# A change to a kernel

A Trainium2 kernel in raw Bass. Each change is traced through the code before it is run; then its result is given, and at the end why.

## The inputs

From the reference program:

~~~python
kernel_name = 'mk_gnn_resnorm_d2_gnn_r8_2c115c'
~~~

The reference program's inputs, by name, type and shape:

~~~text
x: float32 [12500, 48]
src: int32 [412500]
dst: int32 [412500]
edge_attr_40: float32 [412500, 40]
edge_type_8: int32 [412500]
edge_weight: float32 [412500]
edge_weight1: float32 [412500, 1]
node_type_119: int32 [12500]
node_vec: float32 [12500]
L0_gnn_W1: float32 [48, 40]
L0_gnn_b1: float32 [48]
L0_gnn_W2: float32 [48, 48]
L0_gnn_b2: float32 [48]
L0_gnn_emb: float32 [119, 32]
L0_gnn_adaptW: float32 [32, 32]
L0_gnn_gamma: float32 [48]
L0_gnn_beta: float32 [48]
L1_gnn_weight1: float32 [8, 48, 48]
L1_gnn_weight2: float32 [8, 48, 48]
L1_gnn_bias1: float32 [48]
L1_gnn_bias2: float32 [48]
~~~

## The kernel

This version passes the check below. Parts that the changes do not touch are left out, as marked.

~~~python
from contextlib import ExitStack
import concourse.bass as bass
from concourse import mybir
F32 = mybir.dt.float32
I32 = mybir.dt.int32
I16 = mybir.dt.int16
U8 = mybir.dt.uint8
BF16 = mybir.dt.bfloat16
ALU = mybir.AluOpType
ACT = mybir.ActivationFunctionType
AX = mybir.AxisListType
P = 128
N, H, E, R, Z, G, RELS = 12500, 48, 412500, 40, 119, 32, 8
TILES = 8
GE = TILES * P
NG = 4 * -(-E // (4 * GE))
NODE_TILES = 4
NS = NODE_TILES * P
STEPS = 2 * -(-(N + P) // (2 * NS))
NP = STEPS * NS
PAD_NODE = N
DUMP = NP - P
DW = H + 1 + G
PARTS = 3
WW = PARTS * DW
FG = 4
FP = NG // FG
LOW = 128
HIGH = NP // LOW
BLOCKS = NP // P
MW = H + 1
PI = 3.141592653589793
CUTOFF = 6.0
EPS = 1e-5
def wait_in_loop(eng, c, sem, value):
    eng.wait_ge(sem, value)
    eng.sem_inc(c["waits_passed"], 1)
def ways(eng, c, body):
    windowed = eng.value_load(c["sorted"][0:1, 0:1], min_val=0, max_val=1)
    with eng.If(windowed == 1):
        body(True)
    with eng.Else():
        body(False)
def split(v, step, n, whole, rest, parts):
    v.tensor_copy(parts[0], whole).then_inc(step, 1)
    v.wait_ge(step, n + 1)
    v.tensor_tensor(rest, whole, parts[0], ALU.subtract).then_inc(step, 1)
    v.wait_ge(step, n + 2)
    v.tensor_copy(parts[1], rest).then_inc(step, 1)
    v.wait_ge(step, n + 3)
    v.tensor_tensor(whole, rest, parts[1], ALU.subtract).then_inc(step, 1)
    v.wait_ge(step, n + 4)
    v.tensor_copy(parts[2], whole).then_inc(step, 1)
def prepare_edges(nc, t, c):
    with ExitStack() as ctx:
        def sb(name, shape, dt=F32):
            return ctx.enter_context(nc.sbuf_tensor("pe_" + name, shape, dt))
        def sem(name):
            return ctx.enter_context(nc.semaphore("pe_" + name))
        COLS = [P, NG, TILES]
        ROWS = [FP, FG, GE]
        zeros = sb("zeros", [P, NP // (2 * P) * MW])
        dist = sb("dist", COLS)
        inside = sb("inside", COLS)
# ... lines 65 to 77 left out
        ps_base = ctx.enter_context(nc.psum_tensor("pe_ps_base", [P, 512], F32))
        ps_bad = ctx.enter_context(nc.psum_tensor("pe_ps_bad", [1, 512], F32))
# ... lines 80 to 86 left out
        iotas = sem("iotas")
        zeroed = sem("zeroed")
        dve = sem("dve")
        dist_clamped = sem("dist_clamped")
# ... lines 91 to 99 left out
        base_all = sem("base_all")
        block = ctx.enter_context(nc.Block())
        def rows(flat):
            return flat.rearrange("(q a e) -> q a e", q=FP, a=FG)
        @block.sync
        def _(sp):
            sp.dma_start(row_i[0][:], rows(t["dst_flat"])).then_inc(dst_in, 16)
            sp.dma_start(row_i[1][:], rows(t["src_flat"])).then_inc(src_in, 16)
            sp.dma_start(dist[:], t["dist"]).then_inc(dist_in, 16)
            sp.dma_start(col_i[0][:], t["src"]).then_inc(cols_in, 16)
            sp.dma_start(col_i[1][:], t["rel"]).then_inc(cols_in, 16)
            for dst, src in ((c["w1t"][:], t["w1t"]), (c["b1"][:], t["b1"]), (c["w2b"][0:H, :], t["w2t"]),
                             (c["w2b"][H:H + 1, :], t["b2"]), (c["gamma"][:], t["gamma"].partition_broadcast(P)),
                             (c["beta"][:], t["beta"].partition_broadcast(P)),
                             (c["bias2"][:], t["bias2"].partition_broadcast(P)), (c["wa"][:], t["wa"]),
                             (c["ba"][:], t["ba"])):
                sp.dma_start(dst, src).then_inc(consts_in, 16)
            sp.wait_ge(ids_ready, 1)
            sp.dma_start(t["ids16"].rearrange("(q a) r e -> q a r e", a=FG), ids16[:]).then_inc(out, 16)
            sp.dma_start(t["ids8"].rearrange("(q a) r e -> q a r e", a=FG), ids8[:]).then_inc(out, 16)
            sp.wait_ge(row_ready, 1)
            sp.dma_start(t["row"], col_i[1][:]).then_inc(out, 16)
            sp.wait_ge(pack0_ready, 1)
            sp.dma_start(t["pack0"], pack0[:]).then_inc(pack0_out, 16)
            sp.wait_ge(pack0_out, 16)
            sp.dma_start(col_i[0][:], t["dst"]).then_inc(norm_in, 16)
            sp.dma_start(pack0[:, :, 1, :], t["norm"]).then_inc(norm_in, 16)
            sp.wait_ge(pack1_ready, 1)
            sp.dma_start(t["pack1"], pack0[:]).then_inc(out, 16)
            sp.wait_ge(out, 64)
            sp.wait_ge(consts_in, 16 * 9)
        @block.gpsimd
        def _(pool):
            nc.gpsimd.iota(c["iota_p"][:], pattern=[[0, 1]], base=0, channel_multiplier=1).then_inc(iotas, 1)
            nc.gpsimd.iota(c["iota_row"][:], pattern=[[1, P]], base=0, channel_multiplier=0).then_inc(iotas, 1)
            nc.gpsimd.iota(c["dump"][:], pattern=[[0, 1]], base=DUMP, channel_multiplier=1).then_inc(iotas, 1)
            pool.wait_ge(zeroed, 1)
            for k in range(TILES):
                for half in range(2):
                    pool.dma_start(t["acc0"][k].rearrange("(b p a) f -> b p (a f)", b=2, p=P)[half],
                                   zeros[:]).then_inc(c["acc0_done"][k], 16)
            for k in range(TILES):
                pool.wait_ge(c["acc0_done"][k], 32)
        @block.vector
        def _(v):
            v.memset(zeros[:], 0.0).then_inc(zeroed, 1)
            v.memset(half_pi[:], PI / 2).then_inc(dve, 1)
            v.memset(c["ones"][:], 1.0).then_inc(dve, 1)
# ... lines 148 to 155 left out
            v.tensor_scalar(c["after"][:], c["iota_rowf"][:], c["iota_pf"][:], None, ALU.is_gt).then_inc(dve, 1)
            v.tensor_scalar(c["earlier_mask"][:], c["iota_rowf"][:], c["iota_pf"][:], None, ALU.is_lt)
            v.tensor_scalar(c["ident"][:], c["iota_rowf"][:], c["iota_pf"][:], None, ALU.is_equal).then_inc(dve, 1)
            v.wait_ge(dist_in, 16)
            v.tensor_scalar(inside[:], dist[:], CUTOFF, None, ALU.is_lt).then_inc(dve, 1)
            v.scalar_tensor_tensor(dist[:].rearrange("p g k -> p (g k)"), dist[:].rearrange("p g k -> p (g k)"), -1.0,
                                   dist[:].rearrange("p g k -> p (g k)"), ALU.mult, ALU.max).then_inc(dve, 1)
            v.wait_ge(dve, 12)
            v.tensor_scalar(dist[:], dist[:], CUTOFF, None, ALU.min).then_inc(dist_clamped, 1)
            v.wait_ge(dst_in, 16)
            v.tensor_reduce(top[:], row_i[0][:], AX.X, ALU.max).then_inc(dve, 1)
            v.tensor_reduce(low[:], row_i[0][:], AX.X, ALU.min).then_inc(dve, 1)
            v.tensor_copy(first[:], row_i[0][:, :, 0]).then_inc(dve, 1)
            v.tensor_copy(ids16[:, :, 1, :], row_i[0][:]).then_inc(dve, 1)
            v.wait_ge(dve, 15)
            v.scalar_tensor_tensor(top[:], top[:], float(1 - P), first[:], ALU.add, ALU.subtract).then_inc(dve, 1)
            v.tensor_tensor(low[:], first[:], low[:], ALU.subtract).then_inc(dve, 1)
            v.wait_ge(dve, 18)
            v.tensor_tensor(top[:], top[:], low[:], ALU.max).then_inc(dve, 1)
            v.wait_ge(dve, 19)
            v.tensor_reduce(worst[:], top[:], AX.X, ALU.max).then_inc(dve, 1)
            v.wait_ge(dve, 20)
            v.tensor_scalar(worst[:], worst[:], 0.0, None, ALU.is_gt).then_inc(worst_ready, 1)
            v.wait_ge(src_in, 16)
            v.tensor_copy(ids16[:, :, 0, :], row_i[1][:]).then_inc(dve, 1)
            v.tensor_scalar(row_i[0][:], row_i[1][:], 7, None, ALU.arith_shift_right).then_inc(dve, 1)
            v.wait_ge(dve, 22)
            v.tensor_copy(ids8[:, :, 0, :], row_i[0][:]).then_inc(dve, 1)
            v.wait_ge(dve, 23)
            v.tensor_scalar(row_i[0][:], row_i[1][:], LOW - 1, None, ALU.bitwise_and).then_inc(dve, 1)
            v.wait_ge(dve, 24)
            v.tensor_copy(ids8[:, :, 1, :], row_i[0][:]).then_inc(ids_ready, 1)
            v.wait_ge(cols_in, 32)
            v.tensor_copy(pack0[:, :, 0, :], col_i[0][:]).then_inc(dve, 1)
            v.scalar_tensor_tensor(col_i[1][:].rearrange("p g k -> p (g k)"), col_i[0][:].rearrange("p g k -> p (g k)"),
                                   float(RELS), col_i[1][:].rearrange("p g k -> p (g k)"), ALU.mult, ALU.add)\
             .then_inc(row_ready, 1)
            v.wait_ge(cosine, 1)
            v.tensor_scalar(dist[:], dist[:], 1.0, 0.5, ALU.add, ALU.mult).then_inc(dve, 1)
            v.wait_ge(dve, 26)
            v.tensor_tensor(pack0[:, :, 1, :], dist[:], inside[:], ALU.mult).then_inc(pack0_ready, 1)
            v.wait_ge(bad_ready, 1)
            v.tensor_scalar(c["sorted"][:], ps_bad[0:1, 0:1], 0.0, None, ALU.is_equal).then_inc(dve, 1)
            v.wait_ge(norm_in, 32)
            v.tensor_copy(base_f[:], col_i[0][0:1, :, 0]).then_inc(base_ready, 1)
            v.wait_ge(base_ready, 1)
            v.tensor_scalar(col_i[0][:], col_i[0][:], P - 1, None, ALU.bitwise_and).then_inc(dve, 1)
            v.wait_ge(dve, 28)
            v.tensor_copy(pack0[:, :, 0, :], col_i[0][:]).then_inc(pack1_ready, 1)
            v.wait_ge(base_all, 1)
            v.tensor_copy(base_i[:], ps_base[:, 0:NG]).then_inc(dve, 1)
            v.wait_ge(dve, 29)
            v.tensor_scalar(c["block"][:], base_i[0:1, :], 7, None, ALU.arith_shift_right).then_inc(dve, 1)
            v.tensor_scalar(offset_i[:], base_i[:], P - 1, None, ALU.bitwise_and).then_inc(dve, 1)
            v.wait_ge(dve, 31)
            v.tensor_scalar(c["in_first"][:], offset_i[:], c["iota_pf"][:], None, ALU.is_le).then_inc(dve, 1)
            v.tensor_scalar(c["in_next"][:], offset_i[:], c["iota_pf"][:], None, ALU.is_gt).then_inc(dve, 1)
            v.wait_ge(dve, 33)
        @block.scalar
        def _(act):
            act.wait_ge(dve, 1)
            act.wait_ge(dist_clamped, 1)
            act.activation(dist[:], dist[:], ACT.Sin, bias=half_pi[:], scale=-PI / CUTOFF).then_inc(cosine, 1)
        @block.tensor
        def _(pe):
            pe.wait_ge(worst_ready, 1)
            pe.matmul(ps_bad[0:1, 0:1], worst[:], c["ones"][0:FP, 0:1], start=True, stop=True).then_inc(bad_ready, 1)
            pe.wait_ge(base_ready, 1)
            pe.matmul(ps_base[:, 0:NG], c["ones"][0:1, :], base_f[:], start=True, stop=True).then_inc(base_all, 1)
def prepare_nodes(nc, t, c):
    with ExitStack() as ctx:
        def sb(name, shape, dt=F32):
            return ctx.enter_context(nc.sbuf_tensor("pn_" + name, shape, dt))
        def sem(name):
            return ctx.enter_context(nc.semaphore("pn_" + name))
        emb = sb("emb", [Z, G])
        rest_e = sb("rest_e", [Z, G])
        embT = sb("embT", [G, Z])
        adaptT = sb("adaptT", [G, G])
        adapted = sb("adapted", [Z, G])
        z_hl = sb("z_hl", [HIGH, LOW], I32)
        zrow = sb("zrow", [P, 2, NS], I32)
        onehot = sb("onehot", [P, 2, NS])
        row = sb("row", [P, 2, NODE_TILES, DW])
        rest = sb("rest", [P, NODE_TILES, DW])
        parts = sb("parts", [P, 2, NODE_TILES, PARTS, DW], BF16)
        ps_emb = ctx.enter_context(nc.psum_tensor("pn_ps_emb", [P, 512], F32))
        ps_ej = ctx.enter_context(nc.psum_tensor("pn_ps_ej", [P, 2, NODE_TILES, 512 // NODE_TILES], F32))
# ... lines 244 to 251 left out
        parts_out = [sem(f"parts_out{s}") for s in range(2)]
        block = ctx.enter_context(nc.Block())
        def load(sp, n, s):
            sp.dma_start(zrow[:, s, :], t["z"][bass.DynSlice(n * NS, NS)].partition_broadcast(P)).then_inc(nodes_in[s], 16)
            sp.dma_start(row[:, s, :, 0:MW], node_rows(t["x_mult"], n)).then_inc(nodes_in[s], 16)
        def store(sp, i, s):
            wait_in_loop(sp, c, parts_ready, i * 2 + s + 1)
            sp.dma_start(t["window_rows"][bass.DynSlice((i * 2 + s) * NS, NS), :].rearrange("(a p) f -> p a f", p=P),
                         parts[:, s, :, :, :].rearrange("p a r f -> p a (r f)")).then_inc(parts_out[s], 16)
        @block.sync
        def _(sp):
            for dst, src in ((embT[:], t["embT"]), (adaptT[:], t["adaptT"]), (emb[:], t["emb"]),
                             (z_hl[:], t["z"].rearrange("(h l) -> h l", l=LOW))):
                sp.dma_start(dst, src).then_inc(emb_in, 16)
            load(sp, 0, 0)
            load(sp, 1, 1)
            with sp.Fori(0, STEPS // 2 - 1) as i:
                for s in range(2):
                    store(sp, i, s)
                    wait_in_loop(sp, c, parts_out[s], i * 16 + 16)
                    load(sp, i * 2 + s + 2, s)
            for s in range(2):
                store(sp, STEPS // 2 - 1, s)
            for s in range(2):
                sp.wait_ge(parts_out[s], STEPS // 2 * 16)
        @block.vector
        def _(v):
            v.wait_ge(emb_in, 64)
            v.tensor_copy(c["z_table"][:], z_hl[:])
            split(v, step, 0, emb[:], rest_e[:], [c["emb_parts"][:, n, :] for n in range(PARTS)])
            v.wait_ge(adapted_in_psum, 1)
            v.tensor_copy(adapted[:], ps_emb[0:Z, 0:G]).then_inc(adapted_ready, 1)
            with v.Fori(0, STEPS // 2) as i:
                for s in range(2):
                    n = i * 2 + s
                    v.wait_ge(nodes_in[s], i * 32 + 32)
                    v.wait_ge(step, n * 6 + 5)
                    v.tensor_scalar(onehot[:, s, :], zrow[:, s, :], c["iota_pf"][:], None, ALU.is_equal).then_inc(onehot_ready, 1)
                    v.wait_ge(looked_up, n + 1)
                    v.tensor_copy(row[:, s, :, MW:DW], ps_ej[:, s, :, 0:G]).then_inc(step, 1)
                    v.wait_ge(step, n * 6 + 6)
                    split(v, step, n * 6 + 6, row[:, s, :, :], rest[:], [parts[:, s, :, m, :] for m in range(PARTS)])
                    v.wait_ge(step, n * 6 + 11)
                    v.sem_inc(parts_ready, 1)
        @block.tensor
        def _(pe):
            pe.wait_ge(emb_in, 64)
            pe.matmul(ps_emb[0:Z, 0:G], embT[:], adaptT[:], start=True, stop=True).then_inc(adapted_in_psum, 1)
            pe.wait_ge(adapted_ready, 1)
            with pe.Fori(0, STEPS // 2) as i:
                for s in range(2):
                    wait_in_loop(pe, c, onehot_ready, i * 2 + s + 1)
                    for a in range(NODE_TILES):
                        last = pe.matmul(ps_ej[:, s, a, 0:G], onehot[0:Z, s, a * P:(a + 1) * P], adapted[:],
                                         start=True, stop=True)
                    last.then_inc(looked_up, 1)
def one_of_equals(v, c, step, base, key_col, key_row, same, earlier, count, dump_off, index):
    v.tensor_tensor(same, key_row.rearrange("p (t j) -> p t j", t=TILES),
                    key_col.unsqueeze(2).broadcast_to([P, TILES, P]), ALU.is_equal).then_inc(step, 1)
    v.tensor_tensor(dump_off, c["dumpf"][:].broadcast_to([P, TILES]), key_col, ALU.subtract).then_inc(step, 1)
    v.wait_ge(step, base + 1)
    v.tensor_tensor(earlier, same, c["earlier_mask"][:].unsqueeze(1).broadcast_to([P, TILES, P]), ALU.mult).then_inc(step, 1)
    v.wait_ge(step, base + 3)
    v.tensor_reduce(count, earlier, AX.X, ALU.add).then_inc(step, 1)
    v.wait_ge(step, base + 4)
    v.scalar_tensor_tensor(dump_off, count, 0.0, dump_off, ALU.is_gt, ALU.mult).then_inc(step, 1)
    v.wait_ge(step, base + 5)
    return v.tensor_tensor(index, key_col, dump_off, ALU.add)
def layer0_edges(nc, t, c):
    with ExitStack() as ctx:
        def sb(name, shape, dt=F32):
            return ctx.enter_context(nc.sbuf_tensor("e0_" + name, shape, dt))
        def sem(name):
            return ctx.enter_context(nc.semaphore("e0_" + name))
        def ps(name, shape):
            return ctx.enter_context(nc.psum_tensor("e0_" + name, shape, F32))
        HALF = TILES // 2
# ... lines 329 to 343 left out
        before = sb("before", [P, 2, TILES, P], BF16)
# ... lines 345 to 388 left out
        step = sem("step")
        block = ctx.enter_context(nc.Block())
        acc_done = c["acc0_done"]
        def wide(x, n):
            return x.unsqueeze(2).broadcast_to([P, TILES, n])
# ... lines 394 to 410 left out
        def loads(sp, windowed):
            with sp.Fori(0, NG // 2) as i:
                for s in range(2):
                    load(sp, i, s, windowed)
        def scatters_of_all(pool, windowed):
            def gathers(i, s):
                wait_in_loop(pool, c, pack_in[s], i * 32 + 32)
                for k in range(TILES):
                    nc.gpsimd.indirect_dma_start(raw[:, s, k, :], None, t["window_rows"],
                                                 bass.IndirectOffsetOnAxis(ap=dst_col[s][:, k:k + 1], axis=0)).then_inc(gathered[s], 16)
            def scatters(i, s):
                wait_in_loop(pool, c, summed_ready, i * 2 + s + 1)
                for k in range(TILES):
                    wait_in_loop(pool, c, acc_done[k], (i * 2 + s) * 16 + 32)
                    nc.gpsimd.indirect_dma_start(t["acc0"][k], bass.IndirectOffsetOnAxis(ap=index[s][:, k:k + 1], axis=0),
                                                 summed[:, s, k, :], None, compute_op=ALU.add).then_inc(acc_done[k], 16)
            if windowed:
                with pool.Fori(0, NG // 2) as i:
                    scatters(i, 0)
                    scatters(i, 1)
            else:
                gathers(0, 0)
                with pool.Fori(0, NG // 2 - 1) as i:
                    gathers(i, 1)
                    scatters(i, 0)
# ... lines 436 to 440 left out
            for k in range(TILES):
                pool.wait_ge(acc_done[k], NG * 16 + 32)
        def turns(eng, turn):
            turn(0, 0, 0, True)
            turn(1, 1, 0, False)
            with eng.Fori(1, NG // 2) as i:
                turn(i * 2, 0, i, False)
                turn(i * 2 + 1, 1, i, False)
        def act_all(act, windowed):
            def silu(g, s, half):
                act.wait_ge(pre_ready, g * 2 + half + 1)
                act.activation(c["silu"][0:H, s, half * 512:(half + 1) * 512], ps_pre[:], ACT.Silu,
                               bias=c["b1"][:]).then_inc(silu_ready, 1)
            def take_sum(g, s):
                act.wait_ge(sum_ready, g + 1)
                for k in range(TILES):
                    act.wait_ge(acc_done[k], g * 16 + 16)
                act.activation(index[s][:], index_f[:, s, :], ACT.Copy)
                act.activation(summed[:, s, :, :], ps_sum[:, 0:TILES * MW].rearrange("p (t f) -> p t f", t=TILES),
                               ACT.Copy).then_inc(summed_ready, 1)
            def turn(g, s, i, first):
                silu(g, s, 0)
                if not isinstance(g, int) or g >= 2:
                    take_sum(g - 2, s)
                act.wait_ge(same_ready, g + 1)
                act.activation(same_f[:, s, :, :], same[:, s, :, :], ACT.Copy).then_inc(same_f_ready, 1)
                if windowed:
                    act.wait_ge(rows_in_psum, g + 1)
                    act.activation(of_dst[:, s, :, :].rearrange("p (b t) f -> p b t f", b=2),
                                   ps_row[:, :, 0:HALF * DW].rearrange("p b (t f) -> p b t f", t=HALF), ACT.Copy).then_inc(of_dst_ready, 1)
                silu(g, s, 1)
# ... lines 472 to 474 left out
        def pe_all(pe, windowed):
            def pre(g, s, half, first):
                if not (first and half == 0):
                    wait_in_loop(pe, c, silu_ready, g * 2 + half)
                pe.matmul(ps_pre[:], c["w1t"][:], attr[:, s, half * 512:(half + 1) * 512], start=True, stop=True)\
                  .then_inc(pre_ready, 1)
            def emb_of_src(g, s, first):
                wait_in_loop(pe, c, type_ready, g + 1)
                if not first:
                    wait_in_loop(pe, c, emb_used, g)
                for k in range(TILES):
                    for n in range(PARTS):
                        last = pe.matmul(ps_emb[:, k * G:(k + 1) * G], is_type[:, k * P:(k + 1) * P], c["emb_parts"][:, n, :],
                                         start=(n == 0), stop=(n == PARTS - 1))
                last.then_inc(emb_ready, 1)
            def sums(g, s):
                wait_in_loop(pe, c, msg_ready, g + 1)
                wait_in_loop(pe, c, same_f_ready, g + 1)
                if not (isinstance(g, int) and g == 0):
                    wait_in_loop(pe, c, summed_ready, g)
                for k in range(TILES):
                    last = pe.matmul(ps_sum[:, k * MW:(k + 1) * MW], same_f[:, s, k, :], msg[:, s, k, :], start=True, stop=True)
                last.then_inc(sum_ready, 1)
            def turn(g, s, i, first):
# ... lines 499 to 505 left out
                if not first:
                    emb_of_src(g - 1, 1 - s, isinstance(g, int) and g == 1)
                wait_in_loop(pe, c, attr_in[s], i * (32 if windowed else 16) + (32 if windowed else 16))
                pre(g, s, 0, first)
                wait_in_loop(pe, c, z_masked_ready, g + 1)
# ... lines 511 to 543 left out
        def vector_all(v, windowed):
            def embeddings(g, s):
                if windowed:
                    v.wait_ge(of_dst_ready, g + 1)
                else:
                    v.tensor_tensor(of_dst[:, s, :, :], raw[:, s, :, 0:DW], raw[:, s, :, DW:2 * DW], ALU.add).then_inc(c["gather_sums"], 1)
                    v.wait_ge(c["gather_sums"], g * 2 + 1)
# ... lines 551 to 573 left out
            def turn(g, s, i, first):
                v.wait_ge(ids_in[s], i * 48 + 48)
                v.tensor_scalar(is_high[0:HIGH, :], ids8[0:HIGH, s, 0, :], c["iota_pf"][0:HIGH, :], None, ALU.is_equal).then_inc(high_ready, 1)
                v.tensor_tensor(same[:, s, :, :], ids16[:, s, 0, :].rearrange("p (t j) -> p t j", t=TILES), wide(src_early[:, s, :], P),
                                ALU.is_equal).then_inc(same_ready, 1)
                v.wait_ge(z_rows, g + 1)
                v.scalar_tensor_tensor(z_masked[:], ids8[:, s, 1, :], c["iota_pf"][:], ps_z[:], ALU.is_equal, ALU.mult)\
                 .then_inc(z_masked_ready, 1)
                v.wait_ge(same_ready, g + 1)
                v.tensor_tensor(before[:, s, :, :], same[:, s, :, :], c["after"][:].unsqueeze(1).broadcast_to([P, TILES, P]), ALU.mult)\
                 .then_inc(before_ready, 1)
                if windowed:
                    v.tensor_tensor(node_of[:], c["iota_pf"][:], ids16[:, s, 1, 0:1], ALU.add).then_inc(c["node_of_ready"], 1)
                    v.wait_ge(c["node_of_ready"], g + 1)
                    v.tensor_scalar(in_window[:, s, :], ids16[:, s, 1, :], node_of[:], None, ALU.is_equal).then_inc(window_ready, 1)
                    v.wait_ge(window_ready, g + 1)
                v.wait_ge(before_ready, g + 1)
                v.wait_ge(z_masked_ready, g + 1)
                v.sem_inc(ids_free, 1)
                if not first:
                    if isinstance(g, int):
                        j = (g - 1) // 2
                    else:
                        j = i - 1 if s == 0 else i
                    v.wait_ge(pack_in[1 - s], j * (16 if windowed else 32) + (16 if windowed else 32))
                    if not windowed:
                        v.wait_ge(gathered[1 - s], j * 128 + 128)
                    embeddings(g - 1, 1 - s)
                v.wait_ge(z_spread, g + 1)
                v.tensor_scalar(is_type[:], ps_z[0:Z, :], c["iota_pf"][0:Z, :], None, ALU.is_equal).then_inc(type_ready, 1)
                if not first:
                    message(g - 1, 1 - s, (g - 1) * 8)
            v.sem_inc(ids_free, 2)
            v.sem_inc(pack_free, 2)
            turns(v, turn)
            last_in = NG // 2 * (16 if windowed else 32)
            v.wait_ge(pack_in[1], last_in)
            if not windowed:
# ... lines 612 to 615 left out
        def _(sp):
            ways(sp, c, lambda windowed: loads(sp, windowed))
        @block.gpsimd
        def _(pool):
            ways(pool, c, lambda windowed: scatters_of_all(pool, windowed))
        @block.scalar
        def _(act):
            ways(act, c, lambda windowed: act_all(act, windowed))
        @block.tensor
        def _(pe):
            ways(pe, c, lambda windowed: pe_all(pe, windowed))
        @block.vector
        def _(v):
            ways(v, c, lambda windowed: vector_all(v, windowed))
class Steps:
    def __init__(self, sem, each):
        self.sem, self.each, self.n = sem, each, 0
    def then(self, ins):
        ins.then_inc(self.sem, 1)
        self.n += 1
    def wait(self, eng, i):
        eng.wait_ge(self.sem, i * self.each + self.n)
LN_STEPS = 6
def layer_norm(v, c, st, i, y, out, sq, m, rstd, var_ready, root_ready, count):
    before, of = count
# ... lines 641 to 655 left out
def node_rows(ap, i):
    return ap[bass.DynSlice(i * NS, NS), :].rearrange("(a p) f -> p a f", p=P)
def layer0_nodes(nc, t, c):
    with ExitStack() as ctx:
        def sb(name, shape, dt=F32):
            return ctx.enter_context(nc.sbuf_tensor("n0_" + name, shape, dt))
        def sem(name):
            return ctx.enter_context(nc.semaphore("n0_" + name))
# ... lines 664 to 674 left out
        ps_t = ctx.enter_context(nc.psum_tensor("n0_ps_t", [H, 512], F32))
        ps_h1 = ctx.enter_context(nc.psum_tensor("n0_ps_h1", [2 * H, 2, 512], F32))
        ps_h2 = ctx.enter_context(nc.psum_tensor("n0_ps_h2", [P, NODE_TILES, 512], F32))
# ... lines 678 to 689 left out
        wb_in = sem("wb_in")
        block = ctx.enter_context(nc.Block())
        @block.sync
        def _(sp):
            with sp.Fori(0, STEPS) as i:
                for k in range(TILES):
                    sp.dma_start(acc[:, k, :, :], node_rows(t["acc0"][k], i)).then_inc(nodes_in, 16)
                sp.dma_start(x[:], node_rows(t["x"], i)).then_inc(nodes_in, 16)
                wait_in_loop(sp, c, x1_ready, i + 1)
                sp.dma_start(node_rows(t["x1"], i), x1[:]).then_inc(nodes_out, 16)
                wait_in_loop(sp, c, h2_ready, i + 1)
                sp.dma_start(node_rows(t["h2_wide"], i), h2[:]).then_inc(nodes_out, 16)
                wait_in_loop(sp, c, nodes_out, i * 32 + 32)
        @block.vector
        def _(v):
            st = Steps(step, TILES - 1 + 4 + 2 * LN_STEPS + 3)
            wide = [P, NODE_TILES, H]
            v.memset(c["wb"][:], 0.0).then_inc(wb_in, 1)
            with v.Fori(0, STEPS) as i:
                st.n = 0
                v.wait_ge(nodes_in, i * (16 * (TILES + 1)) + 16 * (TILES + 1))
                st.then(v.tensor_tensor(total[:], acc[:, 0, :, :], acc[:, 1, :, :], ALU.add))
                for k in range(2, TILES):
                    st.wait(v, i)
                    st.then(v.tensor_tensor(total[:], total[:], acc[:, k, :, :], ALU.add))
                st.wait(v, i)
                st.then(v.tensor_scalar(m[:], total[:, :, H], 1e-8, None, ALU.max))
                st.wait(v, i)
                st.then(v.reciprocal(m[:], m[:]))
                st.wait(v, i)
                st.then(v.tensor_tensor(y[:], total[:, :, 0:H], m[:].unsqueeze(2).broadcast_to(wide), ALU.mult))
                st.wait(v, i)
                st.then(v.tensor_tensor(y[:], y[:], x[:], ALU.add))
                st.wait(v, i)
                layer_norm(v, c, st, i, y[:], sq[:], sq[:], m[:], rstd[:], var_ready, root_ready, (0, 2))
                st.then(v.tensor_tensor(y[:], sq[:], c["gamma"][:].unsqueeze(1).broadcast_to(wide), ALU.mult))
                st.wait(v, i)
                st.then(v.tensor_tensor(y[:], y[:], c["beta"][:].unsqueeze(1).broadcast_to(wide), ALU.add))
                st.wait(v, i)
                st.then(v.tensor_tensor(y[:], y[:], x[:], ALU.add))
                st.wait(v, i)
                layer_norm(v, c, st, i, y[:], x1[:], sq[:], m[:], rstd[:], var_ready, root_ready, (1, 2))
                v.sem_inc(x1_ready, 1)
                assert st.n == st.each, (st.n, st.each)
                v.wait_ge(x1T_in_psum, i + 1)
                v.tensor_copy(x1T[:], ps_t[:, 0:NS]).then_inc(x1T_ready, 1)
                v.wait_ge(h2_in_psum, i + 1)
                v.tensor_copy(h2[:], ps_h2[:, :, 0:RELS * H]).then_inc(h2_ready, 1)
        @block.scalar
        def _(act):
            act.wait_ge(wb_in, 1)
            for half in range(2):
                act.dma_start(c["wb"][half * H:(half + 1) * H, :, half * H:(half + 1) * H],
                              t["wb"].rearrange("(q b) i o -> b i q o", b=2)[half]).then_inc(c["wb_done"], 16)
            act.wait_ge(c["wb_done"], 32)
            with act.Fori(0, STEPS) as i:
                for n in range(2):
                    act.wait_ge(var_ready, i * 2 + n + 1)
                    act.activation(rstd[:], m[:], ACT.Sqrt, bias=c["eps"][:], scale=1.0 / H).then_inc(root_ready, 1)
                for q in range(RELS // 2):
                    act.wait_ge(h1_in_psum, i * (RELS // 2) + q + 1)
                    act.activation(h1T[:, q, :], ps_h1[:, q % 2, :], ACT.Relu, bias=c["ba"][:]).then_inc(h1_ready, 1)
        @block.tensor
        def _(pe):
            pe.wait_ge(c["wb_done"], 32)
            with pe.Fori(0, STEPS) as i:
                wait_in_loop(pe, c, x1_ready, i + 1)
                for a in range(NODE_TILES):
                    last = pe.transpose(ps_t[:, a * P:(a + 1) * P], x1[:, a, :], c["ident"][:])
                last.then_inc(x1T_in_psum, 1)
                wait_in_loop(pe, c, x1T_ready, i + 1)
                for q in range(RELS // 2):
                    if q >= 2:
                        wait_in_loop(pe, c, h1_ready, i * (RELS // 2) + q - 1)
                    pe.matmul(ps_h1[:, q % 2, :], c["wa"][:, q * 2 * H:(q + 1) * 2 * H], x1T[:], start=True, stop=True)\
                      .then_inc(h1_in_psum, 1)
                wait_in_loop(pe, c, h1_ready, i * (RELS // 2) + RELS // 2)
                for a in range(NODE_TILES):
                    for q in range(RELS // 2):
                        last = pe.matmul(ps_h2[:, a, q * 2 * H:(q + 1) * 2 * H], h1T[:, q, a * P:(a + 1) * P], c["wb"][:, q, :],
                                         start=True, stop=True)
                last.then_inc(h2_in_psum, 1)
def layer1_edges(nc, t, c):
    with ExitStack() as ctx:
        def sb(name, shape, dt=F32):
            return ctx.enter_context(nc.sbuf_tensor("e1_" + name, shape, dt))
        def sem(name):
            return ctx.enter_context(nc.semaphore("e1_" + name))
        row_col = [sb(f"row_col{s}", [P, TILES], I32) for s in range(2)]
        pack = sb("pack", [P, 2, 2, TILES])
        dst_row = sb("dst_row", [P, 2, GE], I32)
        dst_col = sb("dst_col", [P, 2, TILES], I32)
        of_src = sb("of_src", [P, 2, TILES, H])
        same = sb("same", [P, 2, TILES, P])
        earlier = sb("earlier", [P, TILES, P])
        count = sb("count", [P, TILES])
        dump_off = sb("dump_off", [P, TILES])
        index = [sb(f"index{s}", [P, TILES], I32) for s in range(2)]
        msg = sb("msg", [P, 2, TILES, H])
        summed = sb("summed", [P, 2, TILES, H])
        zeros = sb("zeros", [P, NP // (2 * P) * H])
        ps_sum = [ctx.enter_context(nc.psum_tensor(f"e1_ps_sum{s}", [P, 512], F32)) for s in range(2)]
        edges_in = [sem(f"edges_in{s}") for s in range(2)]
        slot_free = sem("slot_free")
        gathered = [sem(f"gathered{s}") for s in range(2)]
        zeroed = sem("zeroed")
        step = sem("step")
        index_ready = sem("index_ready")
        onehot_ready = sem("onehot_ready")
        msg_ready = sem("msg_ready")
        sum_ready = sem("sum_ready")
        summed_ready = sem("summed_ready")
        first_added = sem("first_added")
        next_added = sem("next_added")
        block = ctx.enter_context(nc.Block())
        acc_done = c["acc1_done"]
        def cols(name, g):
            return t[name][:, bass.DynSlice(g, 1), :].rearrange("p g k -> p (g k)")
        def loads(sp, windowed):
            with sp.Fori(0, NG // 2) as i:
                for s in range(2):
                    g = i * 2 + s
                    wait_in_loop(sp, c, slot_free, g + 1)
                    sp.dma_start(row_col[s][:], cols("row", g)).then_inc(edges_in[s], 16)
                    sp.dma_start(pack[:, s, :, :], t["pack1"][:, bass.DynSlice(g, 1), :, :].rearrange("p g r k -> p (g r) k")).then_inc(edges_in[s], 16)
                    if not windowed:
                        sp.dma_start(dst_col[:, s, :], cols("dst", g)).then_inc(edges_in[s], 16)
                        sp.dma_start(dst_row[:, s, :],
                                     t["dst_flat"][bass.DynSlice(g * GE, GE)].partition_broadcast(P)).then_inc(edges_in[s], 16)
        def pool_all(pool, windowed):
            each = 32 if windowed else 64
            def gathers(i, s):
                wait_in_loop(pool, c, edges_in[s], i * each + each)
                for k in range(TILES):
                    nc.gpsimd.indirect_dma_start(of_src[:, s, k, :], None, t["h2"],
                                                 bass.IndirectOffsetOnAxis(ap=row_col[s][:, k:k + 1], axis=0)).then_inc(gathered[s], 16)
            def scatters(i, s):
                wait_in_loop(pool, c, index_ready, i * 2 + s + 1)
                wait_in_loop(pool, c, summed_ready, i * 2 + s + 1)
                for k in range(TILES):
                    wait_in_loop(pool, c, acc_done[k], (i * 2 + s) * 16 + 32)
                    nc.gpsimd.indirect_dma_start(t["acc1"][k], bass.IndirectOffsetOnAxis(ap=index[s][:, k:k + 1], axis=0),
                                                 summed[:, s, k, :], None, compute_op=ALU.add).then_inc(acc_done[k], 16)
            if windowed:
                with pool.Fori(0, NG // 2) as i:
                    gathers(i, 0)
                    gathers(i, 1)
                return
            pool.wait_ge(zeroed, 1)
            for k in range(TILES):
                for half in range(2):
                    pool.dma_start(t["acc1"][k].rearrange("(b p a) f -> b p (a f)", b=2, p=P)[half],
                                   zeros[:]).then_inc(acc_done[k], 16)
            gathers(0, 0)
            with pool.Fori(0, NG // 2 - 1) as i:
                gathers(i, 1)
                scatters(i, 0)
                gathers(i + 1, 0)
                scatters(i, 1)
            gathers(NG // 2 - 1, 1)
            scatters(NG // 2 - 1, 0)
            scatters(NG // 2 - 1, 1)
            for k in range(TILES):
                pool.wait_ge(acc_done[k], NG * 16 + 32)
        def act_all(act):
            with act.Fori(0, NG // 2) as i:
                for s in range(2):
                    g = i * 2 + s
                    act.wait_ge(sum_ready, g + 1)
                    for k in range(TILES):
                        act.wait_ge(acc_done[k], g * 16 + 16)
                    act.activation(summed[:, s, :, :], ps_sum[s][:, 0:TILES * H].rearrange("p (t f) -> p t f", t=TILES),
                                   ACT.Copy).then_inc(summed_ready, 1)
        def pe_all(pe, windowed):
            with pe.Fori(0, NG // 2) as i:
                for s in range(2):
                    g = i * 2 + s
                    wait_in_loop(pe, c, msg_ready, g + 1)
                    for k in range(TILES):
                        at = 0 if windowed else k * H
                        last = pe.matmul(ps_sum[s][:, at:at + H], same[:, s, k, :], msg[:, s, k, :],
                                         start=(k == 0 or not windowed), stop=(k == TILES - 1 or not windowed))
                    last.then_inc(sum_ready, 1)
        def add_to_blocks(v, g, s, at):
            v.wait_ge(sum_ready, g + 1)
            if not (isinstance(g, int) and g == 0):
                v.wait_ge(next_added, g)
            part = ps_sum[s][:, 0:H]
            one = c["agg"][:, bass.DynSlice(at, 1), :].rearrange("p b f -> p (b f)")
            two = c["agg"][:, bass.DynSlice(at + 1, 1), :].rearrange("p b f -> p (b f)")
            v.scalar_tensor_tensor(one, part, c["in_first"][:, bass.DynSlice(g, 1)], one, ALU.mult, ALU.add).then_inc(first_added, 1)
            v.scalar_tensor_tensor(two, part, c["in_next"][:, bass.DynSlice(g, 1)], two, ALU.mult, ALU.add).then_inc(next_added, 1)
        def block_of(v, g):
            return v.value_load(c["block"][0:1, bass.DynSlice(g, 1)], min_val=0, max_val=BLOCKS - 2)
        def windowed_sums(v):
            def messages(g, s, i):
                v.wait_ge(edges_in[s], i * 32 + 32)
                v.tensor_tensor(same[:, s, :, :], c["iota_rowf"][:].unsqueeze(1).broadcast_to([P, TILES, P]),
                                pack[:, s, 0, :].unsqueeze(2).broadcast_to([P, TILES, P]), ALU.is_equal).then_inc(onehot_ready, 1)
                v.wait_ge(gathered[s], i * 128 + 128)
                v.tensor_tensor(msg[:, s, :, :], of_src[:, s, :, :], pack[:, s, 1, :].unsqueeze(2).broadcast_to([P, TILES, H]),
                                ALU.mult).then_inc(onehot_ready, 1)
                v.wait_ge(onehot_ready, g * 2 + 2)
                v.sem_inc(msg_ready, 1)
                v.sem_inc(slot_free, 1)
            v.memset(c["agg"][:], 0.0).then_inc(zeroed, 1)
            v.wait_ge(zeroed, 1)
            v.sem_inc(slot_free, 2)
            messages(0, 0, 0)
            messages(1, 1, 0)
            with v.Fori(1, NG // 2) as i:
                for s in range(2):
                    add_to_blocks(v, i * 2 + (s - 2), s, block_of(v, i * 2 + (s - 2)))
                    messages(i * 2 + s, s, i)
            for s in range(2):
                add_to_blocks(v, NG - 2 + s, s, block_of(v, NG - 2 + s))
        def table_sums(v):
            v.memset(zeros[:], 0.0).then_inc(zeroed, 1)
            v.sem_inc(slot_free, 2)
            with v.Fori(0, NG // 2) as i:
                for s in range(2):
                    g = i * 2 + s
                    base = g * 5
                    v.wait_ge(edges_in[s], i * 64 + 64)
                    for k in range(TILES):
                        v.wait_ge(acc_done[k], g * 16 + 16)
                    one_of_equals(v, c, step, base, dst_col[:, s, :], dst_row[:, s, :], same[:, s, :, :], earlier[:], count[:],
                                  dump_off[:], index[s][:]).then_inc(index_ready, 1)
                    v.wait_ge(gathered[s], i * 128 + 128)
                    v.tensor_tensor(msg[:, s, :, :], of_src[:, s, :, :], pack[:, s, 1, :].unsqueeze(2).broadcast_to([P, TILES, H]),
                                    ALU.mult).then_inc(msg_ready, 1)
                    v.wait_ge(index_ready, g + 1)
                    v.wait_ge(msg_ready, g + 1)
                    v.sem_inc(slot_free, 1)
        @block.sync
        def _(sp):
            ways(sp, c, lambda windowed: loads(sp, windowed))
        @block.gpsimd
        def _(pool):
            ways(pool, c, lambda windowed: pool_all(pool, windowed))
        @block.scalar
        def _(act):
            ways(act, c, lambda windowed: None if windowed else act_all(act))
        @block.tensor
        def _(pe):
            ways(pe, c, lambda windowed: pe_all(pe, windowed))
        @block.vector
        def _(v):
            ways(v, c, lambda windowed: windowed_sums(v) if windowed else table_sums(v))
def collect_tables(nc, t, c):
    with ExitStack() as ctx:
        acc = ctx.enter_context(nc.sbuf_tensor("ct_acc", [P, TILES, NODE_TILES, H], F32))
        acc_in = ctx.enter_context(nc.semaphore("ct_acc_in"))
        step = ctx.enter_context(nc.semaphore("ct_step"))
        summed = ctx.enter_context(nc.semaphore("ct_summed"))
        block = ctx.enter_context(nc.Block())
        def loads(sp):
            sp.sem_inc(summed, 1)
            with sp.Fori(0, STEPS) as i:
                wait_in_loop(sp, c, summed, i + 1)
                for k in range(TILES):
                    sp.dma_start(acc[:, k, :, :], node_rows(t["acc1"][k], i)).then_inc(acc_in, 16)
        def sums(v):
            with v.Fori(0, STEPS) as i:
                v.wait_ge(acc_in, i * (16 * TILES) + 16 * TILES)
                total = c["agg"][:, bass.DynSlice(i * NODE_TILES, NODE_TILES), :]
                v.tensor_tensor(total, acc[:, 0, :, :], acc[:, 1, :, :], ALU.add).then_inc(step, 1)
                for k in range(2, TILES):
                    v.wait_ge(step, i * (TILES - 1) + k - 1)
                    v.tensor_tensor(total, total, acc[:, k, :, :], ALU.add).then_inc(step, 1)
                v.wait_ge(step, i * (TILES - 1) + TILES - 1)
                v.sem_inc(summed, 1)
        @block.sync
        def _(sp):
            ways(sp, c, lambda windowed: None if windowed else loads(sp))
        @block.vector
        def _(v):
            ways(v, c, lambda windowed: None if windowed else sums(v))
def layer1_nodes(nc, t, c):
    with ExitStack() as ctx:
        def sb(name, shape, dt=F32):
            return ctx.enter_context(nc.sbuf_tensor("n1_" + name, shape, dt))
        def sem(name):
            return ctx.enter_context(nc.semaphore("n1_" + name))
        x1 = sb("x1", [P, NODE_TILES, H])
        y = sb("y", [P, NODE_TILES, H])
        sq = sb("sq", [P, NODE_TILES, H])
        res = sb("res", [P, NODE_TILES, H])
        m = sb("m", [P, NODE_TILES])
        rstd = sb("rstd", [P, NODE_TILES])
        nodes_in = sem("nodes_in")
        step = sem("n1_step")
        var_ready = sem("var_ready")
        root_ready = sem("root_ready")
        result_ready = sem("result_ready")
        nodes_out = sem("nodes_out")
        block = ctx.enter_context(nc.Block())
        @block.sync
        def _(sp):
            with sp.Fori(0, STEPS) as i:
                sp.dma_start(x1[:], node_rows(t["x1"], i)).then_inc(nodes_in, 16)
                wait_in_loop(sp, c, result_ready, i + 1)
                sp.dma_start(node_rows(t["out"], i), res[:]).then_inc(nodes_out, 16)
                wait_in_loop(sp, c, nodes_out, i * 16 + 16)
        @block.vector
        def _(v):
            st = Steps(step, 3 + LN_STEPS)
            wide = [P, NODE_TILES, H]
            with v.Fori(0, STEPS) as i:
                st.n = 0
                v.wait_ge(nodes_in, i * 16 + 16)
                st.then(v.tensor_tensor(y[:], c["agg"][:, bass.DynSlice(i * NODE_TILES, NODE_TILES), :], c["bias2"][:].unsqueeze(1).broadcast_to(wide), ALU.add))
                st.wait(v, i)
                st.then(v.tensor_scalar(y[:], y[:], 0.0, None, ALU.max))
                st.wait(v, i)
                st.then(v.tensor_tensor(y[:], y[:], x1[:], ALU.add))
                st.wait(v, i)
                layer_norm(v, c, st, i, y[:], res[:], sq[:], m[:], rstd[:], var_ready, root_ready, (0, 1))
                v.sem_inc(result_ready, 1)
                assert st.n == st.each, (st.n, st.each)
        @block.scalar
        def _(act):
            with act.Fori(0, STEPS) as i:
                act.wait_ge(var_ready, i + 1)
                act.activation(rstd[:], m[:], ACT.Sqrt, bias=c["eps"][:], scale=1.0 / H).then_inc(root_ready, 1)
def program(nc, t):
    with ExitStack() as ctx:
        def sb(name, shape, dt=F32):
            return ctx.enter_context(nc.sbuf_tensor(name, shape, dt))
        def dram(name, shape, dt=F32):
            return nc.dram_tensor(name, shape, dt).ap()
        t["window_rows"] = dram("window_rows", [NP, WW], BF16)
        t["ids16"] = dram("ids16", [NG, 2, GE], I16)
        t["ids8"] = dram("ids8", [NG, 2, GE], U8)
        t["pack0"] = dram("pack0", [P, NG, 2, TILES])
        t["pack1"] = dram("pack1", [P, NG, 2, TILES])
        t["row"] = dram("row_of_edge", [P, NG, TILES], I32)
        t["acc0"] = [dram(f"acc0_{k}", [NP, MW]) for k in range(TILES)]
        t["acc1"] = [dram(f"acc1_{k}", [NP, H]) for k in range(TILES)]
        t["x1"] = dram("x1_rows", [NP, H])
        t["h2_wide"] = dram("h2_rows", [NP, RELS * H])
        t["h2"] = t["h2_wide"].rearrange("n (r f) -> (n r) f", r=RELS)
        c = {
            "iota_p": sb("iota_p", [P, 1], I32), "iota_row": sb("iota_row", [P, P], I32), "dump": sb("dump", [P, 1], I32),
            "iota_pf": sb("iota_pf", [P, 1]), "iota_rowf": sb("iota_rowf", [P, P]), "dumpf": sb("dumpf", [P, 1]),
            "ones": sb("ones", [P, P]), "ones_bf": sb("ones_bf", [P, P], BF16), "eps": sb("eps", [P, 1]), "after": sb("after", [P, P], BF16),
            "earlier_mask": sb("earlier_mask", [P, P]), "ident": sb("ident", [P, P]),
            "sorted": sb("sorted", [1, 1], I32), "z_table": sb("z_table", [HIGH, LOW], BF16),
            "emb_parts": sb("emb_parts", [Z, PARTS, G], BF16), "block": sb("block", [1, NG], I32),
            "in_first": sb("in_first", [P, NG]), "in_next": sb("in_next", [P, NG]), "agg": sb("agg", [P, BLOCKS, H]),
            "gather_sums": ctx.enter_context(nc.semaphore("gather_sums")),
            "node_of_ready": ctx.enter_context(nc.semaphore("node_of_ready")),
            "silu": sb("silu", [64, 2, GE]),
            "w1t": sb("w1t", [R, H]), "b1": sb("b1", [H, 1]), "w2b": sb("w2b", [H + 1, H]),
            "gamma": sb("gamma", [P, H]), "beta": sb("beta", [P, H]), "bias2": sb("bias2", [P, H]),
            "wa": sb("wa", [H, RELS * H]), "ba": sb("ba", [2 * H, 1]), "wb": sb("wb", [2 * H, RELS // 2, 2 * H]),
            "acc0_done": [ctx.enter_context(nc.semaphore(f"acc0_done{k}")) for k in range(TILES)],
            "acc1_done": [ctx.enter_context(nc.semaphore(f"acc1_done{k}")) for k in range(TILES)],
            "waits_passed": ctx.enter_context(nc.semaphore("waits_passed")),
            "wb_done": ctx.enter_context(nc.semaphore("wb_done")),
        }
        prepare_edges(nc, t, c)
        prepare_nodes(nc, t, c)
        layer0_edges(nc, t, c)
        layer0_nodes(nc, t, c)
        layer1_edges(nc, t, c)
        collect_tables(nc, t, c)
        layer1_nodes(nc, t, c)
def kernel(x, src, dst, edge_attr_40, edge_type_8, edge_weight, edge_weight1, node_type_119, node_vec,
           L0_gnn_W1, L0_gnn_b1, L0_gnn_W2, L0_gnn_b2, L0_gnn_emb, L0_gnn_adaptW, L0_gnn_gamma, L0_gnn_beta,
           L1_gnn_weight1, L1_gnn_weight2, L1_gnn_bias1, L1_gnn_bias2):
    import numpy as np
    import concourse.bacc as bacc
    from concourse.bass_utils import run_bass_kernel_spmd as run
    def edges(a, fill):
        flat = np.full(NG * GE, fill, a.dtype)
        flat[:E] = a.reshape(E)
        return np.ascontiguousarray(flat.reshape(NG, TILES, P).transpose(2, 0, 1)), flat
    def nodes(a):
        rows = np.zeros((NP, *a.shape[1:]), a.dtype)
        rows[:N] = a
        return rows
    src_cols, src_flat = edges(np.asarray(src), PAD_NODE)
    dst_cols, dst_flat = edges(np.asarray(dst), PAD_NODE)
    attr = np.zeros((R, NG * GE), np.float32)
    attr[:, :E] = np.asarray(edge_attr_40).T
    wa = np.asarray(L1_gnn_weight1)
    arrays = {
        "src": src_cols, "dst": dst_cols, "src_flat": src_flat, "dst_flat": dst_flat,
        "rel": edges(np.asarray(edge_type_8), 0)[0], "dist": edges(np.asarray(edge_weight), 0)[0],
        "norm": edges(np.asarray(edge_weight1), 0)[0], "attr": attr,
        "x": nodes(np.asarray(x)), "z": nodes(np.asarray(node_type_119)),
        "x_mult": nodes(np.concatenate([np.asarray(x), np.asarray(node_vec)[:, None]], 1)),
        "w1t": np.asarray(L0_gnn_W1).T, "b1": np.asarray(L0_gnn_b1)[:, None], "w2t": np.asarray(L0_gnn_W2).T,
        "b2": np.asarray(L0_gnn_b2)[None, :], "emb": np.asarray(L0_gnn_emb), "embT": np.asarray(L0_gnn_emb).T,
        "adaptT": np.asarray(L0_gnn_adaptW).T, "gamma": np.asarray(L0_gnn_gamma), "beta": np.asarray(L0_gnn_beta),
        "bias2": np.asarray(L1_gnn_bias2), "ba": np.tile(np.asarray(L1_gnn_bias1), 2)[:, None],
        "wa": wa.transpose(1, 0, 2).reshape(H, RELS * H), "wb": np.asarray(L1_gnn_weight2),
    }
    arrays = {name: np.ascontiguousarray(a) for name, a in arrays.items()}
    nc = bacc.Bacc("TRN2", target_bir_lowering=False, num_devices=1)
    t = {name: nc.dram_tensor(f"in_{name}", a.shape, mybir.dt.from_np(a.dtype), kind="ExternalInput").ap()
         for name, a in arrays.items()}
    t["out"] = nc.dram_tensor("result", (NP, H), F32, kind="ExternalOutput").ap()
    program(nc, t)
    r = run(nc, [{f"in_{name}": a for name, a in arrays.items()}], core_ids=[0])
    return r.results[0]["result"][:N]
~~~

## The check

Each version is built for the chip and then run in the instruction-level simulator with its race detector on. The run must end, and the outputs must be finite and agree with the reference within bounds. A version can fail by a data race, a semaphore race, a deadlock, NaN or inf, wrong values, a read of memory that it has not written, or a refusal by the build. The simulator fills memory that was never written with NaN and refuses most reads of bytes that still belong to an earlier tile.

## Change 1, to the kernel above

~~~diff
--- before.py
+++ after.py
@@ -195,7 +195,7 @@
             v.wait_ge(dve, 26)
             v.tensor_tensor(pack0[:, :, 1, :], dist[:], inside[:], ALU.mult).then_inc(pack0_ready, 1)
             v.wait_ge(bad_ready, 1)
-            v.tensor_scalar(c["sorted"][:], ps_bad[0:1, 0:1], 0.0, None, ALU.is_equal).then_inc(dve, 1)
+            v.tensor_scalar(c["sorted"][:], ps_bad[0:1, 0:1], -1.0, None, ALU.is_equal).then_inc(dve, 1)
             v.wait_ge(norm_in, 32)
             v.tensor_copy(base_f[:], col_i[0][0:1, :, 0]).then_inc(base_ready, 1)
             v.wait_ge(base_ready, 1)
~~~

### Trace

1. The diff has one hunk, in the vector block of `prepare_edges`. The immediate of the `tensor_scalar` that writes `c["sorted"]` goes from 0.0 to -1.0. It touches `ps_bad[0:1, 0:1]` as input, `c["sorted"]` ([1,1], I32) as output, and `dve` with the same single increment. No shape, slot or count moves.

2. Legality: an fp32 immediate with `ALU.is_equal`, one PSUM source on VectorE and an SBUF destination, is the same form as before. The `dve` waits 28, 29, 31 and 33 keep their counts.

3. What value results? `worst` passes through `ALU.is_gt` with 0.0, so every entry is 0 or 1. The matmul against `c["ones"][0:FP, 0:1]` sums FP = 404/4 = 101 such entries, giving 0 to 101. Equality with -1.0 never holds, so `c["sorted"]` is 0 for every input. `value_load` has bounds 0 to 1, and 0 is legal.

4. All engines read the same word in `ways`, hence all take `eng.Else()`. No engine can choose another branch than its peers. The outcome rests on the table path being right for any destinations, sorted ones included.

5. Are table scatters unique within one DMA? In layer 1 `one_of_equals` keeps the first edge of equal keys and sends the others to `DUMP` + p. STEPS = 2*ceil(12628/1024) = 26 and NP = 13312, so DUMP = 13184, with dump rows 13184..13311. PAD_NODE is 12500, outside them, and indices stay below NP. Repeated destinations are summed by the matmul with `same`, so sorted input also gives right sums.

6. Same-engine order in `one_of_equals`: increments are same, dump_off (base+2), earlier (base+3), count (base+4), dump_off (base+5), then `index_ready`. The waits base+1, +3, +4, +5 follow those producers. `base = g * 5`: g=0 uses 1..5, g=202 uses 1011..1015, g=403 uses 2016..2020. `earlier_mask` carries no increment, but it is read several blocks later, and later work on the same engine in the first block is waited for.

7. Slot reuse in layer 1, g=2, slot 0: vector and scalar wait for `acc_done[k]` >= 48. Zeroing gives 32 and scatter 0 gives 48; scatter 0 waited for `summed_ready` 1 and `index_ready` 1, so PE's reads of `same` and `msg` and the scalar read of `ps_sum[0]` are done. At g=403 the wait is 6464, exactly scatter 401. The final pool wait is 404*16+32 = 6496.

8. Deadlock? Pool issues gathers(0,0), gathers(0,1), scatters(0,0), gathers(1,0). The last needs `slot_free` 3, released after vector group 0, which needs gathered[0] 128. Scatters(0,1) needs vector group 1, already fed. The closing gathers and scatters cover groups 402 and 403. No cycle forms.

9. Could a wait be met ambiguously? Two zero-fill DMAs per k share `acc1_done[k]`, and the vector and scalar waits at g=0 ask for only 16. The Trainium skill's DMA page warns that increments of two DMAs in flight on one semaphore can mix. What depends on that 16? Index and summed slots have no earlier use at g=0, so no data does. The consuming scatter itself waits for 32, the full count of both. Later increments come one scatter at a time, since each waits for its predecessor. This leaves no data race, though a strict semaphore check might object to the partial wait; the skill does not settle how such a check judges it.

10. PSUM in layer 1: PE writes eight column ranges, k*48 up to 384 of 512, each `start=True, stop=True`. Clearing the bits does not clear other columns' data, and none accumulates further.

11. `collect_tables`: sync increments `summed` to 1, then each vector round adds one, so reloads of `acc` follow the sums. Slices i*4..i*4+3 for i=0..25 fill all 104 blocks of `agg`, so the missing memset leaves nothing unwritten.

12. Layer 0 table path: each group gathers 8 tiles, and vector waits `gathered[1 - s]` for j*128+128, then adds the parts. `window_rows` is fully stored for 26 steps. `acc0_done` reached 32 before this phase, so its waits have no partial ambiguity. Parts of `load`, `embeddings`, `pe_all` and `turn` are left out and remain undecided.

13. Weighing: the change disables the window shortcut and selects the general path, which computes the same result. The riskiest new access is the accumulating scatter into `acc1`, closed by `wait_in_loop(pool, c, acc_done[k], (i * 2 + s) * 16 + 32)`. The residual danger is the g=0 wait for 16 in layer 1. A pass is the forecast, with a semaphore race as the chief alternative.

Verdict before the run: it passes the check (chance of passing: 69 in 100).

### Result

The version failed with a semaphore race.

~~~text
SemaphoreRace: DVE (I-3747) waits for semaphore $110 acc1_done0 >= 16, which can be met by Pool (I-3052) (incremented it to 16) and also by Pool (I-3053) (incremented it to 32): on hardware the wait may pass after either.
~~~

## Why change 1 failed

Another version passed the same check. Against the failing version:

~~~diff
--- before.py
+++ after.py
@@ -769,6 +769,25 @@
                         last = pe.matmul(ps_h2[:, a, q * 2 * H:(q + 1) * 2 * H], h1T[:, q, a * P:(a + 1) * P], c["wb"][:, q, :],
                                          start=True, stop=True)
                 last.then_inc(h2_in_psum, 1)
+def zero_tables(nc, t, c):
+    with ExitStack() as ctx:
+        zeros = ctx.enter_context(nc.sbuf_tensor("zt_zeros", [P, NP // (2 * P) * H], F32))
+        zeroed = ctx.enter_context(nc.semaphore("zt_zeroed"))
+        block = ctx.enter_context(nc.Block())
+        def fills(pool):
+            pool.wait_ge(zeroed, 1)
+            for k in range(TILES):
+                for half in range(2):
+                    pool.dma_start(t["acc1"][k].rearrange("(b p a) f -> b p (a f)", b=2, p=P)[half],
+                                   zeros[:]).then_inc(c["acc1_done"][k], 16)
+            for k in range(TILES):
+                pool.wait_ge(c["acc1_done"][k], 32)
+        @block.gpsimd
+        def _(pool):
+            ways(pool, c, lambda windowed: None if windowed else fills(pool))
+        @block.vector
+        def _(v):
+            ways(v, c, lambda windowed: None if windowed else v.memset(zeros[:], 0.0).then_inc(zeroed, 1))
 def layer1_edges(nc, t, c):
     with ExitStack() as ctx:
         def sb(name, shape, dt=F32):
@@ -787,7 +806,6 @@
         index = [sb(f"index{s}", [P, TILES], I32) for s in range(2)]
         msg = sb("msg", [P, 2, TILES, H])
         summed = sb("summed", [P, 2, TILES, H])
-        zeros = sb("zeros", [P, NP // (2 * P) * H])
         ps_sum = [ctx.enter_context(nc.psum_tensor(f"e1_ps_sum{s}", [P, 512], F32)) for s in range(2)]
         edges_in = [sem(f"edges_in{s}") for s in range(2)]
         slot_free = sem("slot_free")
@@ -835,11 +853,6 @@
                     gathers(i, 0)
                     gathers(i, 1)
                 return
-            pool.wait_ge(zeroed, 1)
-            for k in range(TILES):
-                for half in range(2):
-                    pool.dma_start(t["acc1"][k].rearrange("(b p a) f -> b p (a f)", b=2, p=P)[half],
-                                   zeros[:]).then_inc(acc_done[k], 16)
             gathers(0, 0)
             with pool.Fori(0, NG // 2 - 1) as i:
                 gathers(i, 1)
@@ -904,7 +917,6 @@
             for s in range(2):
                 add_to_blocks(v, NG - 2 + s, s, block_of(v, NG - 2 + s))
         def table_sums(v):
-            v.memset(zeros[:], 0.0).then_inc(zeroed, 1)
             v.sem_inc(slot_free, 2)
             with v.Fori(0, NG // 2) as i:
                 for s in range(2):
@@ -1052,6 +1064,7 @@
         prepare_nodes(nc, t, c)
         layer0_edges(nc, t, c)
         layer0_nodes(nc, t, c)
+        zero_tables(nc, t, c)
         layer1_edges(nc, t, c)
         collect_tables(nc, t, c)
         layer1_nodes(nc, t, c)
~~~

In `pool_all`'s table path each `acc_done[k]` takes two fill DMAs, `half` 0 and 1, each `.then_inc(acc_done[k], 16)`, with no wait between them. `table_sums` at g=0 runs `v.wait_ge(acc_done[k], g * 16 + 16)`, which is >= 16. The total goes 0, 16, 32 while this wait can be pending. The message names increments to 16 (I-3052) and to 32 (I-3053), likely the two halves of k=0. It reports the race because either increment can meet the wait.

The earlier kernel has these lines too. There `== 0.0` could give `sorted` = 1, so `windowed` returned before them; its pass implies that branch was taken. With -1.0 the sum 0..101 never matches.

The repair's `zero_tables` issues the fills and waits for 32 before `layer1_edges`; the fills leave `pool_all`. The >= 16 wait then starts already met, provided one block ends before the next starts. That orders the event rather than hiding it.

On a chip the DMA page agrees that such a count does not say which bytes landed. Yet at g=0 the wait guards no reused slot, and each first scatter waits for 32, so by the code no data is harmed: checker only (not run on a chip).

The trace in hindsight. Step 9 reached the spot and let it go. It found that the "vector and scalar waits at g=0 ask for only 16" against two fills, then asked whether data depended on the wait, and ended "a strict semaphore check might object". The verdict assumed that harmless data means a pass. The check printed above lists a semaphore race as its own failure, apart from a data race, and the message shows what counts as one: 16 can be met by either half's increment. No data hazard is needed.

Steps 3 and 4 had already made the table path certain, so the fault was certain as well. Step 13 still called it a "residual danger". Step 12 held the contrast: `acc0_done` is waited to 32 in `prepare_edges` before its consumers start, while `acc1_done` was filled beside its waiters.

These recounts hold: FP = 101, NG = 404, NP = 13312, waits 6464 and 6496.

To carry over. When a change forces a branch that the passing run did not take, check each first-trip wait in it against every increment on that semaphore. Two unordered 16s that can both arrive while a wait for 16 is pending are a semaphore race for this checker even if no data depends on the wait.
